# A change to a kernel

A Trainium2 kernel in raw Bass for eight cores. Each change is traced through the code before it is run; then its result is given, and at the end why.

## The inputs

The reference program's inputs, by name, type and shape, before any split over the cores:

~~~text
L0_attn_x: float32 [8, 4096, 1024]
L0_attn_W_in: float32 [1024, 1024]
L0_attn_W_alpha: float32 [1024, 1024]
L0_attn_b_alpha: float32 [1024]
L0_attn_W_beta: float32 [1024, 1024]
L0_attn_b_beta: float32 [1024]
L0_attn_W_v: float32 [1024, 1024]
L0_attn_b_v: float32 [1024]
L0_attn_W_out: float32 [1024, 1024]
L0_ffn_gamma1: float32 [1024]
L0_ffn_Wq: float32 [1024, 1024]
L0_ffn_bq: float32 [1024]
L0_ffn_Wdown: float32 [1024, 64]
L0_ffn_bdown: float32 [64]
L0_ffn_Wup: float32 [64, 2048]
L0_ffn_bup: float32 [2048]
L0_ffn_Wo: float32 [1024, 1024]
L0_ffn_bo: float32 [1024]
L0_ffn_gamma2: float32 [1024]
L0_ffn_Wg: float32 [1024, 8]
L0_ffn_bg: float32 [8]
L0_ffn_We: float32 [8, 1024, 1024]
~~~

## The kernel

This version passes the check below. Parts that the changes do not touch are left out, as marked.

~~~python
import contextlib
import numpy as np
import concourse.bass as bass
import concourse.mybir as mybir
from concourse.alu_op_type import AluOpType as OP
from concourse.bass_utils import run_bass_kernel_spmd
F32 = mybir.dt.float32
BF16 = mybir.dt.bfloat16
AF = mybir.ActivationFunctionType
AX = mybir.AxisListType.X
D = 1024
NCH = 8
TT = 512
NB = 4
NT = 8
# ... lines 16 to 20 left out
W0 = 2
NM = 3
NE = 3
NPL = 64
NEV = 18
LA = 5
def n_plain(tau):
    return NPL if tau < W0 else 16 if tau == NT - 1 else 0
# ... lines 29 to 36 left out
def plain_base(tau):
    return sum(n_plain(q) for q in range(tau))
# ... lines 39 to 63 left out
def n_wo(t):
    return npieces(t - 1) - n_abv(t) - n_t2(t) - 2 - sum(n_s0(t)) - sum(a + b for a, b in n_att(t)) - n_end(t)
def split_unit(n):
    tau = 0
# ... lines 68 to 76 left out
    return tau, NEU + 4 * pr + (F_T2, F_T1, F_T4, F_T3)[i - 1], (i - 1, F_PAIRS.index(pr))
# ... lines 78 to 84 left out
def form_unit(g, which):
    tau = g // 2
    return ubase(tau) + 4 * PAIRS[tau].index(F_PAIRS[g]) + POS[which]
def form_halves(g, form):
    return 8 * g + 2 * F_ORDER.index(form) + 2
# ... lines 90 to 92 left out
            if form_unit(g, which) == n:
                return form_halves(g, form)
    return 0
IN_Y = (0, 1, 6)
EVN = (1, 3, 1, 1, 1, 1, 1)
def ev_count(tau, i, tb):
    return NEV * (tau - W0) + 2 * sum(EVN[:i]) + EVN[i] * (tb + 1)
def free_count(tau, i, tb):
    return ev_count(tau, i, tb) - (2 if i == 1 else 0)
def preps(tau, k):
    if k < n_plain(tau):
        return []
    i, sl = block_of(tau, k)
    r, h = sl - 2 * first_pair(tau), width(tau) // 2
    if i == 0:
        return [("A11", sl)] + ([("S1", sl - h)] if r >= h else [])
    if i == 1:
        return ([("S1", sl + h)] if r < h else []) + [("S2", sl)]
    return {2: [], 3: [("A22", sl)], 4: [("S3", sl)], 5: [("A12", sl)], 6: [("S4", sl)]}[i]
def prep_base(tau):
    return sum(7 * width(q) for q in range(W0, tau))
def prep_count(tau, k):
    return prep_base(tau) + sum(len(preps(tau, q)) for q in range(k + 1))
# ... lines 116 to 121 stand in the diff
        if all(f in fs for f in funcs):
            return idx
    raise ValueError(f"no act table set with {funcs}")
def build_program():
    nc = bass.Bass("TRN2", target_bir_lowering=False, dynamic_dma_scratch_size=8192)
    SET_SILU = _act_set_id(nc, [AF.Silu, AF.Tanh, AF.Identity, AF.Copy])
    SET_LNE = _act_set_id(nc, [AF.Ln, AF.Exp, AF.Square, AF.Identity, AF.Copy])
    T = NT * TT
    def dram_in(name, shape, dt=F32):
        return nc.dram_tensor(name, shape, dt, kind="ExternalInput").ap()
    xin = dram_in("x", [T, D])
    xout = nc.dram_tensor("out", [T, D], F32, kind="ExternalOutput").ap()
    wall_d = dram_in("wall", [(NMU + NEU) * 128, 4096])
    wdn_d = dram_in("wdn", [128, 1024])
    wup_d = dram_in("wup", [128, 1024])
    wg_d = dram_in("wg", [128, 64])
    cpf_d = dram_in("cpf", [128, 64])
    cph_d = dram_in("cph", [128, 64])
    bo_d = dram_in("bo", [128, D])
    bgb_d = dram_in("bgb", [128, 32])
    idb_d = dram_in("idb", [128, 128], BF16)
    qm_d = dram_in("qm", [8, 8192], BF16)
    km_d = dram_in("km", [8, 8192], BF16)
# ... lines 145 to 152 left out
    tm = sb("tm", [128, 4096], BF16)
    F1 = sb("F1", [128, 4096], BF16)
# ... lines 155 to 159 left out
    X = sb("X", [128, 8192], BF16)
    Y = sb("Y", [128, 8192], BF16)
# ... lines 162 to 173 left out
    bob = sb("bob", [128, D], F32)
    bgb = sb("bgbs", [128, 32], F32)
    idb = sb("idbs", [128, 128], BF16)
# ... lines 177 to 181 left out
    sml = sb("sml", [128, 128], F32)
# ... lines 183 to 186 left out
    xT = X[:, 0:4096]
    Xf = X[:, :].bitcast(F32)
    tm1 = Y[:, 4096:8192]
# ... lines 190 to 196 left out
    ub = R3
# ... lines 198 to 208 left out
    bk = [ctx.enter_context(nc.psum_tensor(f"bank{i}", [128, 512], F32)) for i in range(8)]
    bkb = [b[:, :].bitcast(BF16) for b in bk]
    s_c1, s_c2, s_bo = sem("s_const1"), sem("s_const2"), sem("s_bo")
    s_sw = sem("s_smallw")
    s_xb = [sem(f"s_xb{i}") for i in range(NB)]
# ... lines 214 to 219 left out
    s_xq = [sem(f"s_xq{i}") for i in range(NB)]
# ... lines 221 to 226 left out
    p_s, p_ptv, p_o, p_wo = sem("p_s"), sem("p_ptv"), sem("p_o"), sem("p_wo")
    p_t3, p_gate, p_ec = sem("p_t3"), sem("p_gate"), sem("p_ec")
    a_xp, a_abv, a_sh, a_ln2, a_h = sem("a_xp"), sem("a_abv"), sem("a_sh"), sem("a_ln2"), sem("a_h")
    a_z, a_q, a_vv, a_p, a_o = sem("a_z"), sem("a_q"), sem("a_vv"), sem("a_p"), sem("a_o")
    a_r3, a_h2, a_ge, a_l1, a_l1a = sem("a_r3"), sem("a_h2"), sem("a_ge"), sem("a_l1"), sem("a_l1a")
    v_set, v_t1, v_sc, v_g, v_x1 = sem("v_set"), sem("v_t1"), sem("v_sc"), sem("v_g"), sem("v_x1")
    v_st2, v_nm2, v_t2, v_k, v_vd = sem("v_st2"), sem("v_nm2"), sem("v_t2"), sem("v_k"), sem("v_vd")
    v_mx, v_rs, v_ptv, v_o, v_u = sem("v_mx"), sem("v_rs"), sem("v_ptv"), sem("v_o"), sem("v_u")
    v_nb3, v_t3, v_gm, v_gt = sem("v_nb3"), sem("v_t3"), sem("v_gm"), sem("v_gt")
    v_st1, v_nm1, v_ev, v_xu = sem("v_st1"), sem("v_nm1"), sem("v_ev"), sem("v_xu")
    v_pr, v_gtc, v_ec = sem("v_pr"), sem("v_gtc"), sem("v_ec")
    p_gt, s_gw, s_gb, a_u = sem("p_gt"), sem("s_gw"), sem("s_gb"), sem("a_u")
    g_set, g_pn, v_fm = sem("g_set"), sem("g_pn"), sem("v_fm")
    s_t1, s_t2, s_wd, g_wd = sem("s_t1"), sem("s_t2"), sem("s_wd"), sem("g_wd")
# ... lines 241 to 243 left out
    def orow(t, j, hl, r):
        oT = tm if t == 0 else F1
# ... lines 246 to 253 left out
    def gt_bank(t):
        return bkb[7 if t < NT - 1 else 3]
    def wbank(t, mc):
        return bk[(4 + mc % 2, 6 + mc % 2, (6, 7, 4, 5)[mc % 4])[min(t, 2)]]
    def t3bank(t, p):
        return bkb[(4, 5, 7, 2)[p] if t == 0 else p]
    def sp_prog(sync):
        sync.dma_start(out=cpf[:, :], in_=cpf_d).then_inc(s_c1, 16)
        sync.dma_start(out=cph[:, :], in_=cph_d).then_inc(s_c1, 16)
        sync.dma_start(out=idb[:, :], in_=idb_d).then_inc(s_c1, 16)
        for b in range(NB):
            sync.dma_start(out=xs[0][:, b * D:(b + 1) * D],
# ... lines 266 to 279 left out
        def load_e(idx):
# ... lines 281 to 286 left out
            elif idx < NE:
# ... lines 288 to 297 left out
        def load_x(t):
# ... lines 299 to 301 left out
            sync.dma_start(out=xs[sl][:, :].rearrange("p (b f) -> p b f", f=D),
                           in_=xin[t * TT:(t + 1) * TT, :].rearrange("(b p) f -> p b f", p=128)
                           ).then_inc(s_x[sl], 16)
        def load_xl(t, b):
            if b >= 2:
                sync.wait_ge(a_l1a, t * 4 + b - 1)
            sync.dma_start(out=xst[b % 2], in_=xin[t * TT + b * 128:t * TT + (b + 1) * 128, :]
                           ).then_inc(s_xl[b % 2], 16)
        def xt_out(t):
            for b in range(NB):
                sync.wait_ge(a_l1a, t * 4 + b + 1)
                sync.dma_start(out=xT.rearrange("p (k n) -> p k n", n=TT)[:, :, b * 128:(b + 1) * 128],
                               in_=tm[:, b * D:(b + 1) * D], transpose=True).then_inc(s_t1, 16)
        done = [0]
        def store(tau, b):
            sync.dma_start(out=xout[tau * TT + b * 128:tau * TT + (b + 1) * 128, :],
                           in_=xs[tau % 2][:, b * D:(b + 1) * D]).then_inc(s_o[tau % 2], 16)
        def ec(t, n):
            tau = t - 1
            for _ in range(n):
                p = done[0]
                done[0] += 1
                k = p - pbase(tau)
                if k % 4 == 3 if k < n_plain(tau) else k % 2 == 1:
# ... lines 326 to 334 stand in the diff
                    store(tau, 2)
                    store(tau, 3)
                if k == npieces(tau) - 1:
                    for tb in range(2):
                        sync.wait_ge(v_ev, ev_count(tau, 6, tb))
                        store(tau, tb)
        sync.wait_ge(s_xb[2], 16)
        load_x(1)
        sync.wait_ge(c_cm, 20)
        for u in range(12):
            wb(u)
        for u in range(2, 6):
            sync.wait_ge(s_cv[u], 16)
        sync.wait_ge(p_abv, 24 + 16)
        sync.dma_start(out=qt[64:72, :], in_=qm_d).then_inc(s_c2, 16)
        sync.dma_start(out=kt[64:72, :], in_=km_d).then_inc(s_c2, 16)
        sync.dma_start(out=bgb[:, :], in_=bgb_d).then_inc(s_c2, 16)
        sync.wait_ge(g_wd, 1)
        sync.dma_start(out=bob[:, :], in_=bo_d).then_inc(s_bo, 16)
        wb(12)
        wb(13)
        for i in range(NE):
            load_e(i)
        for t in range(1, NT):
            m0 = t * NMU
            if t >= 2:
# ... lines 361 to 363 left out
                ec(t, n_abv(t))
                for b in range(NB):
                    sync.wait_ge(a_h, t * 4 + b + 1)
                    sync.dma_start(out=F2[:, :].rearrange("p (k n) -> p k n", n=TT)[:, :, b * 128:(b + 1) * 128],
                                   in_=tm[:, b * D:(b + 1) * D], transpose=True).then_inc(s_t2, 16)
                load_m(m0 + 11)
                load_m(m0 + 12)
                ec(t, 2)
                if t + 1 < NT:
                    load_xl(t + 1, 0)
                    load_xl(t + 1, 1)
                ec(t, n_t2(t) - 2)
            else:
                sync.wait_ge(v_xu, 4)
                load_xl(2, 0)
                load_xl(2, 1)
            ec(t, 1)
            sync.wait_ge(p_wq, t * 8 + 4)
            load_m(m0 + 13)
            ec(t, 1)
            sync.wait_ge(p_wq, t * 8 + 8)
            load_m(m0 + 14)
            ec(t, sum(n_s0(t)))
            for j in range(16):
                ec(t, sum(n_att(t)[j]))
                if t + 1 < NT:
                    if j in (3, 6):
                        load_xl(t + 1, 1 + j // 3)
                    if j == 14 and t > W0:
# ... lines 393 to 405 stand in the diff
                load_m(m0 + 17)
                sync.wait_ge(p_win, t * 8 + 8 + 8)
                load_m(m0 + 18)
                if t + 1 > W0 and t + 2 < NT:
                    if t == W0:
                        sync.wait_ge(s_fo[F_T2], 64)
                    for b in range(NB):
                        sync.dma_start(out=Xf[:, b * D:(b + 1) * D],
                                       in_=xin[(t + 2) * TT + b * 128:(t + 2) * TT + (b + 1) * 128, :]
                                       ).then_inc(s_xq[b], 16)
            ec(t, n_end(t))
        ec(NT, npieces(NT - 1))
        sync.wait_ge(s_o[0], 64 * 4)
        sync.wait_ge(s_o[1], 64 * 4)
    def pool_prog(gp):
        g1b = cpf[:, C_G1:C_G1 + 8].rearrange("p (k o) -> p k o", o=1).broadcast_to((128, 8, 128))
        def ld(h):
            u, hf = h // 2, h % 2
            gp.dma_start(out=stgh[h % 4],
                         in_=wall_d[u * 128:(u + 1) * 128, hf * 2048:(hf + 1) * 2048]).then_inc(s_ld[h % 4], 16)
        def cm(u):
            for hf in range(2):
                h = 2 * u + hf
# ... lines 429 to 480 left out
        gp.dma_start(out=bob[:, :], in_=wdn_d).then_inc(s_wd, 16)
# ... lines 482 to 485 left out
        gp.tensor_tensor(wdnb[:, :].rearrange("p (k n) -> p k n", n=128),
                         bob[:, :].rearrange("p (k n) -> p k n", n=128), g1b, OP.mult).then_inc(g_wd, 1)
# ... lines 488 to 506 left out
        gp.wait_ge(p_wo, 4)
# ... lines 508 to 527 left out
    def pe_prog(pe):
        done = [0]
        def ec_plain(tau, k):
# ... lines 531 to 537 left out
            if k >= n_banks(tau) or tau == 1:
                pe.wait_ge(v_ec, plain_base(tau) + k - n_banks(tau) + 1)
# ... lines 540 to 546 left out
        def ec_block(tau, k):
# ... lines 548 to 551 left out
            if i == 0 and new:
                pe.wait_ge(v_gtc, tau - W0 + 1)
                if n_plain(tau):
                    pe.wait_ge(v_ec, plain_base(tau) + 13 + tb)
# ... lines 556 to 559 left out
            elif new and i > 1:
# ... lines 561 to 569 left out
        def ec(t, n):
            tau = t - 1
            for _ in range(n):
                k = done[0] - pbase(tau)
                (ec_plain if k < n_plain(tau) else ec_block)(tau, k)
                done[0] += 1
        def pieces_out(tau):
            if tau < W0:
                pe.wait_ge(v_ec, plain_base(tau + 1))
            else:
                pe.wait_ge(v_ev, NEV * (tau - W0 + 1))
        def gate_t(tau):
            pe.wait_ge(v_gt, tau + 1)
            for b in range(NB):
                mm = pe.transpose(gt_bank(tau)[0:12, b * 128:(b + 1) * 128], gat[:, b * 12:(b + 1) * 12], idb[:, :])
            mm.then_inc(p_gt, 1)
        def wait_m(t, u):
            idx = t * NMU + u
            if t < 2:
                pe.wait_ge(c_cm, 2 * u + 2)
                return w0s[u]
            pe.wait_ge(s_wm[idx % NM], 16 * len(range(idx, 2 * NMU - 1, -NM)))
            return wm[idx % NM]
        def t1(t, parts):
# ... lines 594 to 607 stand in the diff
            for mc in range(NCH):
                if mc % 4 == 0:
# ... lines 610 to 617 stand in the diff
                for kc in range(NCH):
                    if t == 1 and mc == 0 and kc == 0:
                        pe.wait_ge(v_t1, 8)
                    if t == 0 and mc == 0 and kc % 2 == 0:
                        pe.wait_ge(v_t1, kc // 2 + 1)
                    mm = pe.matmul(wbank(t, mc)[:, :],
                                   w[:, (mc % 4) * 1024 + kc * 128:(mc % 4) * 1024 + (kc + 1) * 128],
                                   xin_t[:, kc * 512:(kc + 1) * 512],
                                   start=(kc == 0), stop=(kc == NCH - 1))
                mm.then_inc(p_win, 1)
                if t >= 2 and mc == 5:
                    t3(t - 1)
        def abv(t):
            for ci in range(24):
                mc, j = ci // 3, ci % 3
                if ci % 4 == 0:
                    w = wait_m(t, 2 + ci // 4)
                if t < 2 and ci == 0:
                    pe.wait_ge(a_xp, t * 8 + 8)
                if t >= 2 and ci < 4:
                    pe.wait_ge(v_t3, (t - 1) * 8 + 2 * ci + 2)
                if t == 1 and ci in (0, 3):
                    pe.wait_ge(v_x1, 7 if ci == 0 else 8)
                if mc >= 2:
                    pe.wait_ge(a_abv, t * 24 + ci - 5)
                for kc in range(NCH):
                    if t >= 2 and ci == 0:
                        pe.wait_ge(a_xp, t * 8 + kc + 1)
                    mm = pe.matmul(bk[(mc % 2) * 3 + j][:, :],
                                   w[:, (ci % 4) * 1024 + kc * 128:(ci % 4) * 1024 + (kc + 1) * 128],
                                   (F2 if t < 2 else tm)[:, kc * 512:(kc + 1) * 512],
# ... lines 649 to 655 left out
                if t == 0:
                    if ci == 8:
                        t1(1, (0, 1))
                    if ci == 14:
                        t1(1, (2, 3))
# ... lines 661 to 667 left out
        def wout(t, u):
# ... lines 669 to 680 left out
            for kc in range(NCH):
                mm = pe.matmul(b[:, :], F1[:, kc * 512 + tb * 128:kc * 512 + (tb + 1) * 128],
# ... lines 683 to 685 left out
        def t2(t, parts):
            h = F1 if t == 1 else tm
            for p in parts:
                if p == 0:
                    pe.wait_ge(a_h, t * 4 + 4)
                    if t == 1:
                        pe.wait_ge(v_o, 16)
                        pe.wait_ge(a_o, 16)
                if t == 0:
                    bb = bkb[6 + p % 2]
                    if p >= 2:
                        pe.wait_ge(v_t2, 2 * p - 2)
                else:
                    bb = bkb[(4, 5, 0, 1)[p]]
                for q in range(2):
                    for b in range(NB):
                        kc = 2 * p + q
                        mm = pe.transpose(bb[:, q * 512 + b * 128:q * 512 + (b + 1) * 128],
                                          h[:, b * D + kc * 128:b * D + (kc + 1) * 128], idb[:, :])
                mm.then_inc(p_t2, 1)
        def wdn(t):
            hT = tm1 if t == 0 else F2
# ... lines 708 to 712 left out
            for kc in range(NCH):
                if t == 1 or t == 0 and kc >= 5:
                    pe.wait_ge(v_t2, t * 8 + kc + 1)
                elif t == 0 and kc == 0:
# ... lines 717 to 721 left out
        def wq(t):
            hT = tm1 if t == 0 else F2
            if t == 0:
                pe.wait_ge(a_abv, 48 - 3)
            for mc in range(NCH + 1):
                if mc < NCH:
# ... lines 728 to 731 left out
                    elif t == 1:
                        pe.wait_ge(v_u, 7 + mc)
# ... lines 734 to 762 left out
                if t >= 1 and mc in (2, 5):
                    ec(t, 1)
# ... lines 765 to 778 left out
        def pv(t, j):
            pe.wait_ge(v_ptv, t * 16 + j + 1)
            if j >= 2:
                pe.wait_ge(v_o, t * 16 + j - 1)
                pe.wait_ge(a_o, t * 16 + j - 1)
# ... lines 784 to 789 left out
        def att(t):
            if t >= 1:
                ec(t, n_s0(t)[0])
            score(t, 0)
            if t >= 1:
                ec(t, n_s0(t)[1])
            score(t, 1)
            if t >= 1:
                ec(t, n_s0(t)[2])
            for j in range(16):
                if j + 2 < 16:
                    score(t, j + 2)
                if t >= 1:
                    ec(t, n_att(t)[j][0])
                if j >= 1:
                    pv(t, j - 1)
                if j == 0:
                    pe.wait_ge(a_vv, t * 8 + 8)
                    pe.wait_ge(v_vd, t * 8 + 8)
                if j >= 2:
                    pe.wait_ge(v_ptv, t * 16 + j - 1)
                pe.wait_ge(g_pn, t * 16 + j + 1)
                bb = bkb[2 + j % 2]
                for p in range(2):
                    pe.transpose(bb[:, 512 + p * 128:512 + (p + 1) * 128],
                                 vt[:, (2 * j + p) * 128:(2 * j + p + 1) * 128], idb[:, :])
                for g in range(4):
                    mm = pe.transpose(bb[:, g * 128:(g + 1) * 128],
                                      pb[j % 3][:, g * 128:(g + 1) * 128], idb[:, :])
                mm.then_inc(p_ptv, 1)
                if t >= 1:
                    ec(t, n_att(t)[j][1])
                elif j < 8:
                    wout(1, j)
            pv(t, 15)
        def wo(t):
            oT = tm if t == 0 else F1
# ... lines 827 to 838 stand in the diff
                    mm = pe.matmul(bk[(u + 2) % 4][:, :],
                                   oT[:, kc * 512 + tb * 128:kc * 512 + (tb + 1) * 128],
                                   (w1 if half else w0)[:, kc * 512:(kc + 1) * 512],
                                   start=(kc == 0), stop=(kc == NCH - 1))
                mm.then_inc(p_wo, 1)
        def t3(t):
            for p in range(4):
                if p == 0:
                    pe.wait_ge(a_h2, t * 4 + 4)
                bb = t3bank(t, p)
                h2 = F1 if t == 0 else F2
                for q in range(2):
                    for b in range(NB):
                        kc = 2 * p + q
                        mm = pe.transpose(bb[:, q * 512 + b * 128:q * 512 + (b + 1) * 128],
                                          h2[:, b * D + kc * 128:b * D + (kc + 1) * 128], idb[:, :])
                mm.then_inc(p_t3, 1)
        def gate(t):
            pe.wait_ge(v_t3, t * 8 + 8)
            for b in range(NB):
                for kc in range(NCH):
                    mm = pe.matmul(gate_bank(t)[:, b * 8:(b + 1) * 8],
                                   h2T[:, kc * 512 + b * 128:kc * 512 + (b + 1) * 128],
                                   wgb[:, kc * 8:(kc + 1) * 8],
                                   start=(kc == 0), stop=(kc == NCH - 1))
            mm.then_inc(p_gate, 1)
        pe.wait_ge(s_c1, 48)
        t1(0, range(4))
        win(0)
        abv(0)
        win(1)
        for u in range(8):
            wout(0, u)
        abv(1)
        wq(0)
        att(0)
        t2(1, range(4))
        wo(0)
        wdn(1)
        for t in range(1, NT):
            if t >= 2:
                abv(t)
                ec(t, n_abv(t))
                for u in range(8):
                    wout(t, u)
                ec(t, n_t2(t))
# ... lines 885 to 891 stand in the diff
        ec(NT - 1, n_end(NT - 1))
        t3(NT - 1)
        ec(NT, 2)
        gate(NT - 1)
        ec(NT, 2)
        gate_t(NT - 1)
        ec(NT, npieces(NT - 1) - 4)
    def act_prog(s):
        def load_set(i):
            s.add_instruction(mybir.InstLoadActFuncSet(
                name=nc.get_next_instruction_name(), act_func_set_id=i, ins=[], outs=[]))
        def ln1_rstd(t):
            s.wait_ge(v_st1, t + 1 if t < 2 else t + 7)
            s.activation(out=sml[:, L1:L1 + 4],
                         in_=st1[:, :].rearrange("p (b k) -> p k b", k=2)[:, 1, :],
                         func=AF.Ln, bias=cpf[:, C_E1:C_E1 + 1])
            s.drain()
            s.activation(out=sml[:, R1:R1 + 4], in_=sml[:, L1:L1 + 4], func=AF.Exp,
                         scale=-0.5).then_inc(a_l1, 1)
        def ln1_app(t, b):
            if b == 0:
                s.wait_ge(v_nm1, t + 1)
                if t == 1:
                    s.wait_ge(p_t1, 4)
            s.activation(out=tm1[:, b * D:(b + 1) * D], in_=xs[t][:, b * D:(b + 1) * D],
# ... lines 917 to 925 left out
        def ln1b_app(t, b):
# ... lines 927 to 929 left out
            s.activation(out=tm[:, b * D:(b + 1) * D], in_=xst[b % 2],
                         func=AF.Identity, scale=sml[:, R1 + b:R1 + b + 1],
                         bias=sml[:, N1 + b:N1 + b + 1]).then_inc(a_l1a, 1)
        def win(t, mcs=range(NCH)):
            for mc in mcs:
                s.wait_ge(p_win, t * 8 + mc + 1)
                s.activation(out=(F2 if t < 2 else tm)[:, mc * 512:(mc + 1) * 512], in_=wbank(t, mc)[:, :],
# ... lines 937 to 977 left out
        def ln2_rstd(t):
            s.wait_ge(v_st2, t + 1)
            var = st2[:, :].rearrange("p (b k) -> p k b", k=2)[:, 1, :]
            l2, r2 = L2[t % 2], R2[t % 2]
# ... lines 982 to 985 left out
            s.activation(out=sml[:, r2:r2 + 8], in_=sml[:, l2:l2 + 8], func=AF.Exp,
                         scale=-0.5).then_inc(a_ln2, 1)
        def ln2_app(t, b):
            r2, n2 = R2[t % 2], N2[t % 2]
# ... lines 990 to 993 left out
            s.activation(out=(F1 if t == 1 else tm)[:, b * D:(b + 1) * D], in_=xs[t % 2][:, b * D:(b + 1) * D],
                         func=AF.Identity, scale=sml[:, r2 + 4 + b:r2 + 5 + b],
                         bias=sml[:, n2 + 4 + b:n2 + 5 + b]).then_inc(a_h, 1)
        def ln2b(t, b):
            n = 4 * t - 6 + b + 1
            l2, r2, n2 = L2[t % 2], R2[t % 2], N2[t % 2]
# ... lines 1000 to 1005 left out
            s.activation(out=sml[:, r2:r2 + 8].rearrange("p (k b) -> p k b", b=4)[:, :, b],
# ... lines 1007 to 1009 left out
            s.activation(out=tm[:, b * D:(b + 1) * D], in_=xs[t % 2][:, b * D:(b + 1) * D],
                         func=AF.Identity, scale=sml[:, r2 + 4 + b:r2 + 5 + b],
# ... lines 1012 to 1046 left out
        def oev(t, j):
# ... lines 1048 to 1050 left out
            o.then_inc(a_o, 1)
# ... lines 1052 to 1072 left out
                    if t <= W0 and j % 3 == 2 and j < 12:
                        ln1b_rstd(t + 1, j // 3)
                    if j % 3 == 0 and 3 <= j <= 12:
                        ln1b_app(t + 1, j // 3 - 1)
            for j in range(13, 16):
                oev(t, j)
        def ln3_first():
            n2 = N2[0]
            for b in range(NB + 1):
                if b < NB:
                    s.wait_ge(v_u, 2 * b + 2)
                    s.activation(out=GB[:, 0:D], in_=ub[:, b * D:(b + 1) * D], func=AF.Square,
                                 bias=sml[:, n2 + b:n2 + b + 1], accum_out=sml[:, SS + b:SS + b + 1])
                    s.drain()
                    s.activation(out=sml[:, L3 + b:L3 + b + 1], in_=sml[:, SS + b:SS + b + 1], func=AF.Ln,
                                 scale=1.0 / D, bias=cpf[:, C_E2:C_E2 + 1])
                    s.drain()
                    s.activation(out=sml[:, RU + b:RU + b + 1], in_=sml[:, L3 + b:L3 + b + 1], func=AF.Exp,
                                 scale=-0.5).then_inc(a_r3, 1)
                if b >= 1:
                    s.wait_ge(v_nb3, b)
                    s.activation(out=F1[:, (b - 1) * D:b * D], in_=ub[:, (b - 1) * D:b * D], func=AF.Identity,
                                 scale=sml[:, RU + b - 1:RU + b],
# ... lines 1096 to 1102 stand in the diff
            s.activation(out=sml[:, L3 + b:L3 + b + 1], in_=sml[:, SS + b:SS + b + 1], func=AF.Ln,
                         scale=1.0 / D, bias=cpf[:, C_E2:C_E2 + 1])
            s.drain()
            s.activation(out=sml[:, RU + b:RU + b + 1], in_=sml[:, L3 + b:L3 + b + 1], func=AF.Exp,
                         scale=-0.5).then_inc(a_r3, 1)
        def ln3_app(t, b):
            s.wait_ge(v_nb3, t * 4 + b + 1)
            s.activation(out=F2[:, b * D:(b + 1) * D], in_=ub[:, b * D:(b + 1) * D], func=AF.Identity,
                         scale=sml[:, RU + b:RU + b + 1],
                         bias=sml[:, NB3 + b:NB3 + b + 1]).then_inc(a_h2, 1)
        def ln3(t):
            for b in range(NB):
                ln3_rstd(t, b)
                if 1 <= b < 3:
                    ln3_app(t, b - 1)
            if t + 1 == NT:
                ln3_app(t, 2)
                ln3_app(t, 3)
                return
            load_set(SET_SILU)
            win(t + 1, (0,))
            ln3_app(t, 2)
            win(t + 1, (1,))
            ln3_app(t, 3)
            win(t + 1, range(2, NCH))
        def gate(t):
            s.wait_ge(v_gm, t + 1)
            for b in range(NB):
# ... lines 1131 to 1136 left out
        for b in range(NB):
# ... lines 1138 to 1145 left out
        for b in range(NB):
# ... lines 1147 to 1154 left out
        for t in range(1, NT):
            if t >= 2:
# ... lines 1157 to 1162 left out
                for b in range(NB):
# ... lines 1164 to 1174 left out
    def dve_prog(v):
# ... lines 1176 to 1182 left out
        def slot(buf, sl):
            return buf[:, sl * D:(sl + 1) * D]
        def prep(tau, k):
            for op, sl in preps(tau, k):
# ... lines 1187 to 1194 left out
                elif op == "S1":
# ... lines 1196 to 1198 left out
                elif op == "S2":
# ... lines 1200 to 1202 left out
                elif op == "A22":
                    v.wait_ge(p_ec, pos(tau, 2, sl) + 1)
                    o = v.tensor_tensor(xk3, rows(1, tb), gcol(G_O + pr * 512 + 256, tb), OP.mult)
                elif op == "S3":
                    v.wait_ge(p_ec, pos(tau, 3, sl) + 1)
                    o = v.tensor_tensor(xk, xk, yk, OP.subtract)
                elif op == "A12":
# ... lines 1210 to 1230 left out
        def fm(n):
            for _ in range(n):
                g, i, c = formed[0] // 8, formed[0] % 8 // 2, formed[0] % 2
                formed[0] += 1
                form = F_ORDER[i]
                t1h, t2h, out = (fbuf[f][:, c * 2048:(c + 1) * 2048] for f in (F_T1, F_T2, form))
                if g == 0 and i == 0:
                    v.wait_ge(p_wq, 16)
                    v.wait_ge(s_cv[10], 16)
                elif g >= 1:
                    v.wait_ge(s_fo[form], 16 * g)
                if form == F_T1:
                    o = v.tensor_tensor(out, unit(g, 1, c), unit(g, 0, c), OP.subtract)
                elif form == F_T3:
                    o = v.tensor_tensor(out, unit(g, 3, c), unit(g, 1, c), OP.subtract)
                elif form == F_T2:
                    v.wait_ge(v_fm, form_halves(g, F_T1))
                    o = v.tensor_tensor(out, unit(g, 3, c), t1h, OP.subtract)
                else:
                    v.wait_ge(v_fm, form_halves(g, F_T2))
                    o = v.tensor_tensor(out, unit(g, 2, c), t2h, OP.subtract)
                o.then_inc(v_fm, 1)
        def ec_form(t, n, at):
            for q in range(n):
# ... lines 1255 to 1260 stand in the diff
            e, half = u // 2, u % 2
            dst = xs[tau % 2][:, tb * D + half * 512:tb * D + (half + 1) * 512]
            v.wait_ge(p_ec, p + 1)
            v.scalar_tensor_tensor(dst, plain_bank(tau, k)[:, :], gatf[:, tb * 8 + e:tb * 8 + e + 1], dst,
                                   OP.mult, OP.add).then_inc(v_ec, 1)
        def ec(t, n):
            if t == 0:
                return
            tau = t - 1
            for _ in range(n):
                k = done[0] - pbase(tau)
                done[0] += 1
                more = tau >= W0 and k + LA < npieces(tau)
                if k < n_plain(tau):
                    ec_plain(tau, k)
                    if more:
                        prep(tau, k + LA)
                    continue
                i, sl = block_of(tau, k)
                if more and (sl < 6 or i == 0):
                    prep(tau, k + LA)
                if sl >= 6:
                    tb = sl % 2
                    bank = bk[6 + tb][:, :]
                    c4 = xs[tau % 2][:, :].rearrange("p (h b f) -> p h b f", h=2, f=D)[:, :, tb]
                    v.wait_ge(p_ec, pbase(tau) + k + 1)
                    if i >= 2:
                        v.wait_ge(v_ev, ev_count(tau, i - 1, tb))
                    if i == 0:
                        v.wait_ge(a_u, 2 * (tau - W0) + tb + 1)
                        add(c4[:, 0, 0:512], U[tb][:, :])
                    elif i == 1:
                        v.tensor_tensor(U[tb][:, :], bank, U[tb][:, :], OP.add).then_inc(v_ev, 1)
                        v.wait_ge(v_ev, free_count(tau, 1, tb))
                        add(c4[:, 1].rearrange("p (n f) -> p n f", f=512), twice(U[tb][:, :]))
                        add(c4[:, 0, 512:D], U[tb][:, :])
                    elif i == 2:
                        add(c4[:, :, 512:D], twice(bank))
                    elif i == 4:
                        add(c4[:, 1].rearrange("p (n f) -> p n f", f=512), twice(bank))
                    else:
                        add({3: c4[:, 1, 0:512], 5: c4[:, 0, 0:512], 6: c4[:, 0, 512:D]}[i], bank)
                    if more and i >= 1:
                        prep(tau, k + LA)
# ... lines 1305 to 1311 left out
        def ln1_bn(t, u):
# ... lines 1313 to 1316 left out
            elif u == 0:
# ... lines 1318 to 1321 left out
            for u in (2 * b, 2 * b + 1):
                v.bn_stats(bst1[:, u * 6:(u + 1) * 6], Xf[:, u * 512:(u + 1) * 512])
        def ln1b_bn(t, b):
            v.wait_ge(s_xl[b % 2], 16 * (2 * (t - 2) + b // 2 + 1))
            for u in (2 * b, 2 * b + 1):
                v.bn_stats(bst1[:, u * 6:(u + 1) * 6], xst[b % 2][:, (u % 2) * 512:(u % 2 + 1) * 512])
        def ln1b_aggr(t, b):
            v.drain()
            v.bn_aggr(st1[:, 2 * b:2 * b + 2], bst1[:, b * 12:(b + 1) * 12]).then_inc(v_st1, 1)
        def ln1b_nm(t, b):
            v.wait_ge(a_l1, 4 * t - 6 + b + 1)
            v.scalar_tensor_tensor(sml[:, N1 + b:N1 + b + 1], st1[:, 2 * b:2 * b + 1], -1.0,
                                   sml[:, R1 + b:R1 + b + 1], OP.mult, OP.mult).then_inc(v_nm1, 1)
        def ln1_aggr(t):
            v.drain()
            for b in range(NB):
                r = v.bn_aggr(st1[:, 2 * b:2 * b + 2], bst1[:, b * 12:(b + 1) * 12])
            r.then_inc(v_st1, 1)
        def ln1_nm(t):
            v.wait_ge(a_l1, t + 1 if t < 2 else t + 7)
            v.scalar_tensor_tensor(sml[:, N1:N1 + 4],
                                   st1[:, :].rearrange("p (b k) -> p k b", k=2)[:, 0, :], -1.0,
                                   sml[:, R1:R1 + 4], OP.mult, OP.mult).then_inc(v_nm1, 1)
# ... lines 1345 to 1352 stand in the diff
                            OP.mult).then_inc(v_g, 1)
        def abv(t):
            for mc in range(NCH):
                v.wait_ge(a_abv, t * 24 + mc * 3 + 1)
                v.tensor_scalar(ta[mc % 2], ta[mc % 2], 0.5, 0.5, OP.mult, OP.add)
                v.wait_ge(a_abv, t * 24 + mc * 3 + 3)
                v.scalar_tensor_tensor(tb_[mc % 2], tb_[mc % 2], 1.0, tv[mc % 2], OP.add, OP.mult)
                v.drain()
                v.tensor_tensor_scan(hb[mc % 2], ta[mc % 2], tb_[mc % 2], hcar[:, mc:mc + 1],
                                     OP.mult, OP.add).then_inc(v_sc, 1)
                if mc >= 1:
                    gmul(t, mc - 1)
                if t == 0 and mc in (2, 4):
                    t1(1, range(mc - 2, mc))
                if t == 1 and mc in (4, 6):
                    t2(0, range(2 * mc - 8, 2 * mc - 4))
                if t >= 2 and mc == 0:
                    gates(t - 1)
                if t == W0 and 1 <= mc <= 6:
                    fm(1)
                if t > W0 and t + 1 < NT:
                    if 1 <= mc <= NB:
                        ln1q_bn(t + 1, mc - 1)
                    if mc == NB + 1:
# ... lines 1377 to 1382 left out
        def x1ev(t, u):
            x1 = xs[t % 2]
            sl = slice(u * 512, (u + 1) * 512)
# ... lines 1386 to 1388 left out
            v.scalar_tensor_tensor(x1[:, sl], bk[6 + u % 2 if t == 1 else u % 4][:, :], 0.5, x1[:, sl],
                                   OP.mult, OP.add).then_inc(v_x1, 1)
            v.drain()
            v.bn_stats(bst[:, u * 6:(u + 1) * 6], x1[:, sl])
        def ln2_aggr(t):
            v.drain()
            for b in range(NB):
# ... lines 1396 to 1400 left out
        def ln2b_nm(t, b):
            r2, n2 = R2[t % 2], N2[t % 2]
            v.wait_ge(a_ln2, 4 * t - 6 + b + 1)
            v.scalar_tensor_tensor(
                sml[:, n2:n2 + 8].rearrange("p (k b) -> p k b", b=4)[:, :, b],
                st2[:, 2 * b:2 * b + 1].broadcast_to((128, 2)), -1.0,
                sml[:, r2:r2 + 8].rearrange("p (k b) -> p k b", b=4)[:, :, b],
                OP.mult, OP.mult).then_inc(v_nm2, 1)
        def ln2_nm(t):
            r2, n2 = R2[t % 2], N2[t % 2]
            v.wait_ge(a_ln2, t + 1)
            v.scalar_tensor_tensor(
                sml[:, n2:n2 + 8].rearrange("p (k b) -> p k b", b=4),
                st2[:, :].rearrange("p (b k) -> p k b", k=2)[:, 0:1, :].broadcast_to((128, 2, 4)), -1.0,
                sml[:, r2:r2 + 8].rearrange("p (k b) -> p k b", b=4),
                OP.mult, OP.mult).then_inc(v_nm2, 1)
        def t2(t, kcs):
            hT = tm1 if t == 0 else F2
            for kc in kcs:
                if kc % 2 == 0:
                    v.wait_ge(p_t2, t * 4 + kc // 2 + 1)
                bb = bkb[(6, 7, 6, 7)[kc // 2] if t == 0 else (4, 5, 0, 1)[kc // 2]]
                v.tensor_copy(hT[:, kc * 512:(kc + 1) * 512],
                              bb[:, (kc % 2) * 512:(kc % 2 + 1) * 512]).then_inc(v_t2, 1)
        def kv(t):
            for hd in range(16):
# ... lines 1427 to 1446 left out
                if hd in (5, 11):
                    ec(t, 1)
# ... lines 1449 to 1459 left out
        def oev(t, j):
# ... lines 1461 to 1463 left out
            o.then_inc(v_o, 1)
        def att(t):
            ec(t, n_s0(t)[0])
            smax(t, 0)
            ec(t, n_s0(t)[1])
            smax(t, 1)
            rsum(t, 0)
            ec(t, n_s0(t)[2])
            for j in range(16):
# ... lines 1473 to 1476 left out
                ec(t, n_att(t)[j][0])
# ... lines 1478 to 1480 left out
                v.tensor_copy(ptv[j % 2][:, :], bkb[2 + j % 2][:, 0:768]).then_inc(v_ptv, 1)
                if j >= 1:
                    oev(t, j - 1)
                if t == 0:
                    if 1 <= j <= 8:
                        x1ev(1, j - 1)
                    if j == 8:
                        ln2_aggr(1)
                    if j == 10:
                        ln2_nm(1)
                elif t > W0 and t + 1 < NT:
                    if j == 1:
                        ln1_nm(t + 1)
                elif t <= W0 and j < 12:
                    if j % 3 == 0:
                        ln1b_bn(t + 1, j // 3)
                    if j % 3 == 1:
                        ln1b_aggr(t + 1, j // 3)
                    if j % 3 == 2:
                        ln1b_nm(t + 1, j // 3)
                if 1 <= t <= W0 and j in (13, 14):
                    fm(1)
                ec(t, n_att(t)[j][1])
            oev(t, 15)
# ... lines 1505 to 1520 stand in the diff
            for b in bs:
                sl = slice(b * D, (b + 1) * D)
                v.scalar_tensor_tensor(x1[:, sl], ub[:, sl], sml[:, n2 + b:n2 + b + 1], x1[:, sl],
                                       OP.add, OP.add).then_inc(v_xu, 1)
        def nb3(t, b):
            n2 = N2[t % 2]
            v.wait_ge(a_r3, t * 4 + b + 1)
            v.tensor_tensor(sml[:, NB3 + b:NB3 + b + 1], sml[:, n2 + b:n2 + b + 1], sml[:, RU + b:RU + b + 1],
                            OP.mult).then_inc(v_nb3, 1)
        def t3(t):
            for kc in range(NCH):
                if kc % 2 == 0:
                    v.wait_ge(p_t3, t * 4 + kc // 2 + 1)
                if t == 0 and kc == 0:
                    v.wait_ge(s_cv[9], 16)
                bb = t3bank(t, kc // 2)
                v.tensor_scalar_mul(h2T[:, kc * 512:(kc + 1) * 512],
                                    bb[:, (kc % 2) * 512:(kc % 2 + 1) * 512],
                                    cpf[:, C_G2 + kc:C_G2 + kc + 1]).then_inc(v_t3, 1)
        def gate(t):
            v.wait_ge(p_gate, t + 1)
            if t == 0:
# ... lines 1543 to 1570 left out
        t1(0, range(4))
# ... lines 1572 to 1588 left out
        nb3(0, 3)
# ... lines 1590 to 1593 left out
        xu(0, range(2, NB))
        gates(0)
        for t in range(1, NT):
            if t >= 2:
                gate(t - 1)
                abv(t)
                gmul(t, NCH - 1)
                ec(t, n_abv(t))
                for b in range(NB):
                    x1ev(t, 2 * b)
                    if b >= 1:
                        ln2b_nm(t, b - 1)
                    x1ev(t, 2 * b + 1)
                    ln2b_aggr(t, b)
                early = n_abv(t) >= 8
                ec(t, early)
                ln2b_nm(t, 3)
                if t == W0:
                    ec_form(t, n_t2(t) - early, (2, 4))
                else:
                    ec(t, n_t2(t) - early)
            kv(t)
            att(t)
            if t <= W0:
                ec_form(t, n_wo(t), ((0, 1, 3, 4, 7, 8, 11, 12, 15, 16, 18, 19, 22, 23), (0, 1, 2, 3, 6, 7))[t - 1])
            else:
# ... lines 1620 to 1625 stand in the diff
                t3(t)
        ec(NT - 1, n_end(NT - 1))
        t3(NT - 1)
        gate(NT - 1)
        gates(NT - 1)
        v.drain()
        ec(NT, 4)
        gate_copy(NT - 1)
        ec(NT, npieces(NT - 1) - 4)
    with ctx, nc.Block() as block:
        block.sync(sp_prog)
        block.gpsimd(pool_prog)
        block.tensor(pe_prog)
        block.scalar(act_prog)
        block.vector(dve_prog)
    return nc
def kernel(**inputs):
    import ml_dtypes
    def arr(n):
        return np.asarray(inputs[n], dtype=np.float32)
    def fm(w):
        return w.reshape(8, 128, 8, 128).transpose(2, 1, 0, 3)
    def tmaj(w):
# ... lines 1649 to 1684 left out
    base = {
# ... lines 1686 to 1692 left out
        "bo": np.ascontiguousarray(np.broadcast_to(arr("L0_ffn_bo").reshape(1, D), (128, D))),
        "bgb": np.ascontiguousarray(np.broadcast_to(np.tile(arr("L0_ffn_bg"), 4), (128, 32))),
        "idb": np.eye(128, dtype=ml_dtypes.bfloat16),
# ... lines 1696 to 1707 left out
~~~

## The check

Each version is built for the chip and then run in the instruction-level simulator with its race detector on. The run must end, and the outputs must be finite and agree with the reference within bounds. A version can fail by a data race, a semaphore race, a deadlock, NaN or inf, wrong values, a read of memory that it has not written, or a refusal by the build. The simulator fills memory that was never written with NaN and refuses most reads of bytes that still belong to an earlier tile.

## Change 1, to the kernel above

~~~diff
--- before.py
+++ after.py
@@ -116,6 +116,10 @@
 def prep_of(tau, op, sl):
     every = [p for q in range(npieces(tau)) for p in preps(tau, q)]
     return prep_base(tau) + every.index((op, sl)) + 1
+def halves_first(t):
+    return 0 < t < NT - 1
+def wo_block(t, u):
+    return (u % 4, u // 4) if halves_first(t) else (u // 2, u % 2)
 def _act_set_id(nc, funcs):
     from concourse.hw_specs import get_activation_tables
     for idx, fs in enumerate(get_activation_tables(nc.m.arch).values()):
@@ -326,9 +330,6 @@
                     sync.wait_ge(p_ec, p + 1)
                     load_e(unit_of(tau, k) + NE)
                 if tau < W0:
-                    if k >= NPL - 4:
-                        sync.wait_ge(v_ec, p + 1)
-                        store(tau, k % 4)
                     continue
                 if p == pos(tau, 5, 4):
                     sync.wait_ge(v_ev, ev_count(tau, 4, 1))
@@ -393,13 +394,17 @@
                         sync.wait_ge(p_ec, pos(t - 1, 5, 7) + 1)
                         sync.wait_ge(v_pr, prep_base(t))
                         xt_out(t + 1)
-            if t <= W0:
+            if t == W0:
                 xt_out(t + 1)
             ec(t, n_wo(t))
-            sync.wait_ge(p_wo, t * 8 + 7)
+            sync.wait_ge(p_wo, t * 8 + (4 if halves_first(t) else 7))
             load_m(m0 + 15)
             sync.wait_ge(p_wo, t * 8 + 8)
             load_m(m0 + 16)
+            if t <= W0:
+                for b in range(NB):
+                    sync.wait_ge(v_ec, plain_base(t - 1) + NPL - 3 + b)
+                    store(t - 1, b)
             if t + 1 < NT:
                 load_x(t + 1)
                 sync.wait_ge(p_win, t * 8 + 8 + 4)
@@ -594,14 +599,17 @@
             for p in parts:
                 if p == 0:
                     pe.wait_ge(a_l1a, t * 4 + 4)
+                    if t == 2:
+                        pe.wait_ge(v_o, 32)
+                        pe.wait_ge(a_o, 32)
                 if t == 1 and p >= 2:
                     pe.wait_ge(v_t1, 3 + p)
-                bb = bkb[6 + p % 2 if t == 1 else p]
+                bb = bkb[(p, 6 + p % 2, (4, 5, 0, 1)[p])[t]]
                 for q in range(2):
                     for b in range(NB):
                         kc = 2 * p + q
                         mm = pe.transpose(bb[:, q * 512 + b * 128:q * 512 + (b + 1) * 128],
-                                          tm1[:, b * D + kc * 128:b * D + (kc + 1) * 128], idb[:, :])
+                                          (tm if t == 2 else tm1)[:, b * D + kc * 128:b * D + (kc + 1) * 128], idb[:, :])
                 mm.then_inc(p_t1, 1)
         def win(t):
             xin_t = (F1, tm, X)[min(t, 2)]
@@ -610,8 +618,10 @@
                     w = wait_m(t, mc // 4)
                 if t < 2 and mc >= 2:
                     pe.wait_ge(a_xp, t * 8 + mc - 1)
-                if t >= 2 and mc == 0:
-                    pe.wait_ge(s_t1, 64 * (t - 1))
+                if t == 2 and mc == 0:
+                    pe.wait_ge(v_t1, 12)
+                if t >= 3 and mc == 0:
+                    pe.wait_ge(s_t1, 64 * (t - 2))
                     pieces_out(t - 2)
                 if t >= 2 and mc >= 4:
                     pe.wait_ge(a_xp, t * 8 + mc - 3)
@@ -827,12 +837,14 @@
             w0 = wait_m(t, 12)
             w1 = wait_m(t, 13)
             for u in range(8):
-                tb, half = u // 2, u % 2
+                tb, half = wo_block(t, u)
                 if u == 0:
                     pe.wait_ge(v_o, t * 16 + 16)
                     pe.wait_ge(a_o, t * 16 + 16)
                 if t == 0 and u in (2, 3):
                     pe.wait_ge(v_t2, 10 + 2 * u)
+                if t == 1 and u == 6:
+                    pe.wait_ge(v_t1, 12)
                 if u >= 4:
                     pe.wait_ge(v_u, t * 8 + u - 3)
                 for kc in range(NCH):
@@ -885,7 +897,12 @@
                 wdn(t)
             wq(t)
             att(t)
-            ec(t, n_wo(t))
+            if t == 1:
+                ec(t, 2)
+                t1(2, range(4))
+                ec(t, n_wo(t) - 2)
+            else:
+                ec(t, n_wo(t))
             wo(t)
             if t + 1 < NT:
                 win(t + 1)
@@ -1096,7 +1113,7 @@
                                  bias=sml[:, NB3 + b - 1:NB3 + b]).then_inc(a_h2, 1)
         def ln3_rstd(t, b):
             n2 = N2[t % 2]
-            s.wait_ge(v_u, t * 8 + 2 * b + 2)
+            s.wait_ge(v_u, t * 8 + (5 + b if halves_first(t) else 2 * b + 2))
             s.activation(out=F2[:, b * D:(b + 1) * D], in_=ub[:, b * D:(b + 1) * D], func=AF.Square,
                          bias=sml[:, n2 + b:n2 + b + 1], accum_out=sml[:, SS + b:SS + b + 1])
             s.drain()
@@ -1255,6 +1272,8 @@
                 ec(t, 1)
                 if q in at:
                     fm(1)
+                if t == 1 and q in (2, 5, 6, 9):
+                    t1(2, ((2, 5, 6, 9).index(q),))
         def ec_plain(tau, k):
             p = pbase(tau) + k
             u, tb = plain_unit(tau, k // 4), k % 4
@@ -1345,8 +1364,8 @@
         def t1(t, parts):
             for p in parts:
                 v.wait_ge(p_t1, t * 4 + p + 1)
-                v.tensor_copy((tm if t == 1 else F1)[:, p * 1024:(p + 1) * 1024],
-                              bkb[6 + p % 2 if t == 1 else p]).then_inc(v_t1, 1)
+                v.tensor_copy((F1, tm, xT)[t][:, p * 1024:(p + 1) * 1024],
+                              bkb[(p, 6 + p % 2, (4, 5, 0, 1)[p])[t]]).then_inc(v_t1, 1)
         def gmul(t, mc):
             v.wait_ge(a_sh, t * 8 + mc + 1)
             v.tensor_tensor(F1[:, mc * 512:(mc + 1) * 512], hb[mc % 2], ta[mc % 2],
@@ -1505,16 +1524,20 @@
         def wo(t):
             x1, r2 = xs[t % 2], R2[t % 2]
             for u in range(8):
-                sl = slice(u * 512, (u + 1) * 512)
+                b, half = wo_block(t, u)
+                sl = slice(b * D + half * 512, b * D + (half + 1) * 512)
                 v.wait_ge(p_wo, t * 8 + u + 1)
-                v.scalar_tensor_tensor(ub[:, sl], x1[:, sl], sml[:, r2 + u // 2:r2 + u // 2 + 1],
+                v.scalar_tensor_tensor(ub[:, sl], x1[:, sl], sml[:, r2 + b:r2 + b + 1],
                                        bk[(u + 2) % 4][:, :], OP.mult, OP.add)
                 if t == 0 and u == 0:
                     v.wait_ge(s_bo, 16)
                 v.drain()
-                v.tensor_tensor(ub[:, sl], ub[:, sl], bob[:, (u % 2) * 512:(u % 2 + 1) * 512],
+                v.tensor_tensor(ub[:, sl], ub[:, sl], bob[:, half * 512:(half + 1) * 512],
                                 OP.add).then_inc(v_u, 1)
-                if u in (3, 5, 7):
+                if halves_first(t):
+                    if u >= 6:
+                        nb3(t, u - 6)
+                elif u in (3, 5, 7):
                     nb3(t, u // 2 - 1)
         def xu(t, bs=range(NB)):
             x1, n2 = xs[t % 2], N2[t % 2]
@@ -1620,6 +1643,8 @@
                 ec(t, n_wo(t))
             wo(t)
             xu(t, range(2))
+            if halves_first(t):
+                nb3(t, 2)
             nb3(t, 3)
             xu(t, range(2, NB))
             if t < NT - 1:
~~~

### Trace

1. The hunks in order:
- Helpers `halves_first` (true for t=1..6) and `wo_block`.
- SP `ec`: the stores of tau 0 and 1 leave the k>=60 branch.
- SP loop: `xt_out` only for t==2 here; the `load_m(m0+15)` threshold; stores placed after `load_m(m0+16)`.
- PE `t1` gains t==2 (reads tm, banks 4,5,0,1).
- PE `win`: waits v_t1 12 at t==2; s_t1 renumbered for t>=3; `pieces_out` skipped at t==2.
- PE `wo`: block order and a v_t1 wait at u==6.
- PE main: `ec(t,2)`, `t1(2)`, rest of the pieces.
- ACT `ln3_rstd`: v_u threshold.
- DVE `ec_form`: t1(2) parts at q=2,5,6,9.
- DVE `t1`: third destination xT and its banks.
- DVE `wo`: slices, bias half, nb3 placement.
- DVE main: an extra `nb3(t,2)`.

2. Block order. For t=1, u=0..3 gives (0,0),(1,0),(2,0),(3,0) and u=4..7 gives (0,1)..(3,1). PE and DVE use the same function. The DVE slice is `b*D + half*512`, the scale column `r2+b`, the bias column `half*512`; all match. For t=0 and t=7, (u//2,u%2) gives the old slice u*512.

3. Does ACT see both halves of ub block b? Half 1 of block b is u=4+b, raising v_u to t*8+5+b, which is exactly `5 + b`. For b=3 this is t*8+8. The half-0 write precedes it on DVE, with a `v.drain()` between.

4. nb3 counting. Halves-first trips issue nb3 0 at u=6, 1 at u=7, 2 after `xu(t, range(2))`, then 3. Other trips keep 0,1,2 at u=3,5,7 and 3 afterwards. At u=6, nb3(0) needs a_r3 t*4+1, which ACT gives after v_u t*8+5, raised at u=4. nb3(1) needs v_u t*8+6, raised at u=5. ACT's order is rstd0, rstd1, app0, rstd2, app1, rstd3; app0 needs only nb3(0). nb3(2) waits for rstd2, which follows app0. No cycle, and each count is raised once.

5. Weight slots. With NM=3, m0+15 shares the slot of m0+12, that is w0. Half 0 is u=0..3, so p_wo t*8+4 marks its last reader done. m0+16 replaces w1 after t*8+8. Closed.

6. Stores. For t=1: `plain_base(0)+64-3+b` = 61..64, the old p+1 for k=60..63. For t=2: 125..128. Are all pieces issued by then? SP calls `ec(t, n_end(t))` after this point, while PE and DVE run n_end only for NT-1. Their `done` counters would slip against `pbase` if n_end(1) or n_end(2) were positive, so the 64 pieces end with n_wo. DVE raises v_ec before its wo(t), hence before p_wo t*8+8 can be reached through `v_u`. The stores still precede `load_x(t+1)` into the same xs slot. The s_o totals stay 64 per tile.

7. PE t1(2) inputs. `a_l1a` 12 covers ln1b_app(2, 0..3), issued by ACT at j=3,6,9,12 of att(1). tm is therefore written. Layout: kc=2p+q goes to columns q*512+b*128 of a 1024-wide bf16 bank, copied to xT[p*1024:]; so kc*512+b*128, the same place the DMA transpose filled. The evacuation is a PSUM read into bf16 SBUF, legal for VectorE.

8. Are banks 4,5,0,1 free when t1(2) starts? v_o and a_o 32 are the last head outputs of t=1. The last probabilities were ready by g_pn 32, waited in att at j=15, so score reads are behind that chain. `wo` uses (u+2)%4 and t2 uses the same four banks in other phases. The plain banks for tau 0 are left out, but those pieces run throughout attention beside the same head and score banks.

9. Deadlock between PE and DVE? PE emits pieces 0 and 1 of n_wo, then four parts of transposes into four banks with no v_t1 wait, then piece 2. DVE consumes pieces 0,1,2, then part 0 with p_t1 9; part 1 after q=5, part 2 after q=6, part 3 after q=9 with p_t1 12. PE never waits on v_t1 in this stretch, so no cycle. The t=1 list of form positions reaches 23, so q=9 exists if the call has those trips.

10. Reuse of banks 0 and 1 by wo(1). u=2 writes bank (2+2)%4 = 0 and u=3 writes bank 1, yet the new wait stands at u==6. Can u=2 overwrite part 2 before DVE copies it? Before wo(1), PE's last tau-0 piece, k=63, executes `pe.wait_ge(v_ec, ... k - n_banks(tau) + 1)`. n_banks cannot exceed 8, so v_ec is at least 56, meaning piece 55 is consumed. With n_wo(1) at least 24, k=55 is at least q=15, and DVE issued part 3 just after q=9. The Trainium skill states that VectorE's queue is strict FIFO; it does not say in so many words that completion follows issue. The kernel's `ln1_aggr` puts an increment only on its last bn_aggr and ACT reads all four, resting on the same order. So the copies precede the waited increment, and the wait at u==6 is redundant rather than late. This is the thinnest place.

11. win(2). v_t1 12 covers xT and banks 4,5. Dropping `pieces_out(0)`: wo(1) at u=7 waited v_u 12, raised by DVE wo(1) after every tau-0 piece, so banks 6 and 7 are evacuated. For t=3, s_t1 64 is xt_out(3); for t=4, 128. SP issues xt_out(3) after waiting p_win 24, so win(2) has finished reading xT.

12. Waits lost with xt_out(2). load_xl(3,0) rewrites xst[0] without an a_l1a wait of its own. SP has waited p_wo 16, and PE waited a_l1a 12 before wo(1); closed. ACT's win(2) writes tm only after p_win 17, behind t1(2) on PE, whose matmuls complete in order. Earlier holders of X[:, 0:4096], and any hidden s_t1 wait, are in left-out lines. PE readers of that region precede p_t1, which DVE waits for.

13. Forecast: no printed line fails. The riskiest access is the wo(1) write of bank 0 at u=2, ordered by the v_ec wait of the last plain piece. Next is the xT write by DVE, ordered behind PE by p_t1. A pass is expected, with the left-out aliases of X and the order in step 10 as the remaining doubt; a data race would be the likely failure.

Verdict before the run: it passes the check (chance of passing: 75 in 100).

### Result

The version passed the check. It also gave the right result on a Trainium2 chip.

## Why change 1 passed

A near version failed with a data race:

~~~text
PsumBankConflict: PSUM bank conflict (core 0): PE WRITE(bank4) and the earlier DVE READ(bank4) both use PSUM bank 4, partitions 0-31, and nothing orders them: the earlier instruction is DVE instruction #472 and engine PE is only synchronized with DVE instructions through #470.
Prior Instruction I-17561 : DVE TensorCopy out=[dt.bfloat16@F1_set+262592:[[4096, 64], [16, 2], [512, 8], [1, 8]]] in=[dt.float32@bank4_set+64:[[512, 64], [256, 2], [1, 64]]]  update:S[v_o]++1
[cut]
~~~

From that version to this one:

~~~diff
--- before.py
+++ after.py
@@ -600,4 +600,7 @@
                 if p == 0:
                     pe.wait_ge(a_l1a, t * 4 + 4)
+                    if t == 2:
+                        pe.wait_ge(v_o, 32)
+                        pe.wait_ge(a_o, 32)
                 if t == 1 and p >= 2:
                     pe.wait_ge(v_t1, 3 + p)
@@ -841,4 +844,6 @@
                 if t == 0 and u in (2, 3):
                     pe.wait_ge(v_t2, 10 + 2 * u)
+                if t == 1 and u == 6:
+                    pe.wait_ge(v_t1, 12)
                 if u >= 4:
                     pe.wait_ge(v_u, t * 8 + u - 3)
@@ -894,7 +899,7 @@
             att(t)
             if t == 1:
-                ec(t, 1)
+                ec(t, 2)
                 t1(2, range(4))
-                ec(t, n_wo(t) - 1)
+                ec(t, n_wo(t) - 2)
             else:
                 ec(t, n_wo(t))
@@ -1268,6 +1273,6 @@
                 if q in at:
                     fm(1)
-                if t == 1 and q % 2 == 1 and q < 8:
-                    t1(2, (q // 2,))
+                if t == 1 and q in (2, 5, 6, 9):
+                    t1(2, ((2, 5, 6, 9).index(q),))
         def ec_plain(tau, k):
             p = pbase(tau) + k
~~~

PE's new `t1(2)` starts in banks 4 and 5 right after attention, so it must not overwrite head outputs still being evacuated. The near version's message shows that an attention evacuation reads bank 4: a DVE TensorCopy from `bank4_set` into `F1_set`, updating `v_o`. `orow` selects F1 when t is not 0.

At the last trip, `pv(1, 15)` waits only for `v_o` and `a_o` 30. It also waits for `v_ptv` 32, but DVE issues `oev(t, j - 1)` after the copy that raises it, and `oev(t, 15)` after the loop. Head outputs 31 and 32 are thus not covered.

The near version had no `v_o` wait before the transposes. Its PE was ordered only through DVE #470, and the read was #472. The writer is likely `t1(2)` part 0 and the reader likely `oev(1, 14)`; the message names neither. Here `pe.wait_ge(v_o, 32)` covers both last DVE evacuations, and `pe.wait_ge(a_o, 32)` covers ACT's half.

The deciding rule is the message's, matched by the Trainium skill's PSUM page: two engines may not touch one bank and quadrant unordered. Before the change banks 4 and 5 were next written by `win(2)`, after `wo(1)` had waited for `v_o` and `a_o` 32.

The trace in hindsight. The forecast was right. Step 8 decided it: it names `v_o` and `a_o` 32 as the last head outputs of t=1. Step 5 holds as printed only from t=2: at t=1 `wait_m` returns `w0s[u]`, and whether those buffers share the slots of `load_m` is left out. Step 8 rested partly on left-out lines, since the bank of `pv` is not printed; the near message supplies bank 4. It never said that the attention loop's own waits give PE only 30 of 32. Step 13 ranked the bank 0 write of `wo(1)` as riskiest, while the run that failed did so on bank 4. Step 10 leaned on the unprinted `n_banks` and the unprinted terms of `n_wo`; given those bounds its 56 and q=15 recount correctly. The pass settles, for the checker, the hidden aliases of X in step 12 and the order in step 10. The chip's right result is one run's evidence.

To carry over. When PE work is moved earlier into banks that an attention loop has just filled, count the last evacuations the loop's own waits cover: a wait lagging by two trips leaves the final two outputs open until a later wait covers them.
